# A change to a kernel

A Trainium2 kernel in raw Bass. Each change is traced through the code before it is run; then its result is given, and at the end why.

## The inputs

From the reference program:

~~~python
kernel_name = 'mk_flamingo_gated_d1_seqx_r4_1e13eb'
~~~

The reference program's inputs, by name, type and shape:

~~~text
x: float32 [2, 1024, 256]
ctx_1024: float32 [2, 77, 256]
g_xattn: float32 [1]
g_ffn: float32 [1]
L0_xattn_Wq: float32 [256, 512]
L0_xattn_Wk: float32 [256, 512]
L0_xattn_Wv: float32 [256, 512]
L0_xattn_Wo: float32 [512, 256]
L0_xattn_bo: float32 [256]
L0_ffn_w1: float32 [1024, 256]
L0_ffn_b1: float32 [1024]
L0_ffn_w2: float32 [256, 1024]
L0_ffn_b2: float32 [256]
~~~

## The kernel

This version passes the check below. Parts that the changes do not touch are left out, as marked.

~~~python
from contextlib import ExitStack
import concourse.bass as bass
from concourse import mybir
ALU = mybir.AluOpType
ACT = mybir.ActivationFunctionType
AX = mybir.AxisListType
F32 = mybir.dt.float32
BF16 = mybir.dt.bfloat16
F32R = mybir.dt.float32r
I8 = mybir.dt.int8
P = 128
B, N, D = 2, 1024, 256
M = 77
H, HD = 8, 64
INNER = H * HD
F = 1024
DK = D // P
PAIRS = H // 2
HALF = H // 2 * M
HM = H * M
MP = 2 * M
MW = 80
VW = 2 * MW
HMP = H * MW
MC = HMP // P
FC = F // P
TB = N // P
TILES = B * TB
TP = TILES // 2
SCALE = float(HD) ** -0.5
EPS = 1e-5
AQ, WQ = 16.0, 64.0
WARM = 7
FIRST_OF = tuple(range(0, TILES, 2))
K_LAST = TILES - 4
HEAD0 = 1
WIN = 32
assert HEAD0 + M <= MW and HMP % P == 0 and VW % WIN == 0 and P % WIN == 0
PARTS = ((0, 0), (0, 1), (1, 0))
def flamingo_kernel(nc, x, ctx_in, g_xattn, g_ffn, wq, wk, wv, wo, bo, w1, b1, w2, b2, out):
    x_v = x.rearrange("b (p t) d -> p b t d", p=P)
    out_v = out.rearrange("b (p t) d -> p b t d", p=P)
    with ExitStack() as stack:
        def sb(name, shape, dt=F32):
            return stack.enter_context(nc.sbuf_tensor(name, shape, dt))
        def ps(name, shape):
            return stack.enter_context(nc.psum_tensor(name, shape, F32))
        def sem(name):
            return stack.enter_context(nc.semaphore(name))
# ... lines 50 to 52 left out
        wk_sb = sb("wk_sb", [P, DK, INNER])
        wv_sb = sb("wv_sb", [P, DK, INNER])
# ... lines 55 to 61 left out
        ident = sb("ident", [P, P])
        ident_b = sb("ident_b", [P, P], BF16)
        mhalf = sb("mhalf", [P, 4])
        ctxT = sb("ctxT", [P, DK, MP])
        wqT = sb("wqT", [P, PAIRS, D])
        kT = sb("kT", [P, PAIRS, MP])
        vz = sb("vz", [P, B, PAIRS, VW])
        a_sb = sb("a_sb", [P, 2, B, DK, HM], F32R)
        u_sb = sb("u_sb", [P, 2, B * MC, D], F32R)
        full = sb("full", [P, HM])
        w1q = sb("w1q", [P, FC, D], I8)
        w2q = sb("w2q", [P, DK, F], I8)
        w1T = sb("w1T", [P, DK, F], BF16)
# ... lines 75 to 84 left out
        xn = sb("xn", [P, 2, D])
# ... lines 86 to 100 left out
        sc_ps = ps("sc_ps", [P, 2, 512])
        tr_ps = ps("tr_ps", [P, 1024])
        h_ps = ps("h_ps", [P, 2, 512])
        of_ps = ps("of_ps", [P, 2, 512])
# ... lines 105 to 110 left out
        tr_banks = tr_ps[:, :].rearrange("p (a m) -> p a m", a=2)
# ... lines 112 to 115 left out
        def yT_of(T):
            return yT_last[T] if T in yT_last else yT_ps
        def ffn_of(T):
            return ffn_last[T] if T in ffn_last else ffn_ps
        def head_blocks(z, j, q):
            at = q * (z.shape[3] // 2) + (HEAD0 if z.shape[3] == VW else 0)
            return z[HD * q:HD * q + HD, :, 2 * j:2 * j + 2, at:at + M].rearrange("p b c m -> p c b m")
        def probs_v(T):
            return probs[:, T % 2, :].rearrange("p (h m) -> p h m", m=MW)[:, :, HEAD0:HEAD0 + M]
        def pair_bank(j, q):
            return tr_ps[HD * q:HD * q + HD, 512 * j:512 * j + 2 * MP].rearrange("p (c b m) -> p c b m", c=2, b=B)
        a_banks = {(0, 0): sc_ps[:, :, 0:HALF], (0, 1): of_ps[:, :, 0:HALF],
                   (1, 0): h_ps[:, :, 0:HALF], (1, 1): h_ps[:, :, 0:HALF]}
        def a_of(b, c, part):
            return a_sb[:, part, b, c, :].rearrange("p (a m) -> p a m", a=2)
        def u_of(b, n, part):
            return u_sb[:, part, MC * b + 2 * n:MC * b + min(2 * n + 2, MC), :].rearrange("p c n -> p (c n)")
        u_banks = {(0, 0): h_ps[:, 0, :], (0, 1): h_ps[:, 1, :], (0, 2): ffn_ps,
# ... lines 134 to 136 left out
        wk_in, wq_in, wv_in, wo_in, w1_in, w2_in = (sem(n) for n in (
            "wk_in", "wq_in", "wv_in", "wo_in", "w1_in", "w2_in"))
# ... lines 139 to 142 left out
        k_psum, k_ready = sem("k_psum"), sem("k_ready")
        wqT_psum, wqT_ready = sem("wqT_psum"), sem("wqT_ready")
        a_psum, a_high, a_ready = sem("a_psum"), sem("a_high"), sem("a_ready")
        v_psum, v01_ready, v23_ready = sem("v_psum"), sem("v01_ready"), sem("v23_ready")
        u_psum, u_high, u_ready = sem("u_psum"), sem("u_high"), sem("u_ready")
        tg_ready, bo_high, bo_rows = sem("tg_ready"), sem("bo_high"), sem("bo_rows")
        w1_rounded, w2_rounded, wT_psum, w1T_ready, w2T_ready = (sem(n) for n in (
            "w1_rounded", "w2_rounded", "wT_psum", "w1T_ready", "w2T_ready"))
        b1_step, b1_ready, b2_step, b2_ready = sem("b1_step"), sem("b1_ready"), sem("b2_step"), sem("b2_ready")
        st1_done, mv1_ready, ve1_ready, rstd1_ready = (sem(n) for n in (
            "st1_done", "mv1_ready", "ve1_ready", "rstd1_ready"))
        copied, copied_low = sem("copied"), sem("copied_low")
        xn_first, xn_ready, xT_psum, xT_high, xT_ready = sem("xn_first"), sem("xn_ready"), sem("xT_psum"), sem("xT_high"), sem("xT_ready")
        scores_ready, max_ready, centered, exp_done = sem("scores_ready"), sem("max_ready"), sem("centered"), sem("exp_done")
        den_ready, rden_ready, probs_ready = sem("den_ready"), sem("rden_ready"), sem("probs_ready")
# ... lines 158 to 167 left out
        def live(T):
            return 0 <= T < TILES
# ... lines 170 to 199 left out
        def _(pool):
# ... lines 201 to 207 left out
            def rstd_first(first, end):
                t = slice(first, end)
                pool.wait_ge(mv1_ready, end)
                if first == 0:
                    pool.wait_ge(consts, 2)
                nc.gpsimd.tensor_scalar(ve1[:, t], mv1[:, t, 1], EPS, 1.0, ALU.add, ALU.mult).then_inc(ve1_ready, 1)
                pool.wait_ge(ve1_ready, len([T for T in FIRST_OF if T <= first]))
                nc.gpsimd.tensor_tensor(rstd1[:, t], ve1[:, t], mhalf[:, 0:end - first], ALU.pow).then_inc(rstd1_ready, end - first)
            def softmax_scale(T):
                pool.wait_ge(rden_ready, T + 1)
                nc.gpsimd.tensor_tensor(probs_v(T), probs_v(T), rden[:, T % 2, :].unsqueeze(2).to_broadcast([P, H, M]),
                                        ALU.mult).then_inc(probs_ready, 1)
            def normalise_second(T):
                i = T % 2
                pool.wait_ge(mv2_ready, T + 1)
                nc.gpsimd.tensor_scalar(ve2[:, i, :], mv2[:, i, 1:2], EPS, 1.0 / (AQ * AQ), ALU.add, ALU.mult).then_inc(ve2_ready, 1)
                nc.gpsimd.tensor_scalar(nm2[:, i, :], mv2[:, i, 0:1], -1.0, 1.0, ALU.mult, ALU.mult).then_inc(ve2_ready, 1)
                pool.wait_ge(ve2_ready, 2 * T + 2)
                nc.gpsimd.tensor_tensor(rstd2[:, i, :], ve2[:, i, :], mhalf[:, 0:1], ALU.pow).then_inc(rstd2_ready, 1)
                pool.wait_ge(rstd2_ready, T + 1)
                if T >= 2:
                    pool.wait_ge(yT_psum, T - 1)
                nc.gpsimd.tensor_scalar(yq[:, i, :], x_sb[:, T, :], nm2[:, i, 0:1], rstd2[:, i, 0:1],
                                        ALU.add, ALU.mult).then_inc(yq_ready, 1)
            def a_low(c, n):
                pool.wait_ge(copied, n)
                nc.gpsimd.tensor_tensor(a_sb[:, 1, 1, c, :], full[:, :], a_sb[:, 0, 1, c, :].bitcast(F32),
                                        ALU.subtract).then_inc(copied_low, 1)
            def u_low(n):
                pool.wait_ge(copied, 3)
                nc.gpsimd.tensor_tensor(u_of(1, n, 1), full[:, 0:2 * D], u_of(1, n, 0).bitcast(F32),
                                        ALU.subtract).then_inc(copied_low, 1)
            def bias_rows():
                pool.wait_ge(bo_in, 16)
                pool.wait_ge(u_ready, 1)
                nc.gpsimd.tensor_copy(u_sb[0:1, 0, 0, :], bo_sb[:, :]).then_inc(bo_high, 1)
                pool.wait_ge(bo_high, 1)
                nc.gpsimd.tensor_tensor(u_sb[0:1, 1, 0, :], bo_sb[:, :], u_sb[0:1, 0, 0, :].bitcast(F32),
                                        ALU.subtract).then_inc(bo_rows, 1)
            def bias_rows_again():
                pool.wait_ge(bo_rows, 1)
                pool.wait_ge(u_ready, 4)
                nc.gpsimd.tensor_copy(u_sb[0:1, :, MC, :], u_sb[0:1, :, 0, :].bitcast(F32)).then_inc(bo_rows, 1)
            def hidden_widen(k, n):
                p, half = k // 2, k % 2
                pool.wait_ge(hid_rounded, 2 * k + 1 + n if k <= K_LAST else K_LAST + k + 2)
                c = 4 * half + 2 * n
                nc.gpsimd.tensor_copy(hid[:, p, c:c + 2, :, :].rearrange("p c i r -> p (c i r)"),
                                      hid_q[:, (2 * k + n) % 4, :]).then_inc(hid_ready, 1)
            def hidden_bias():
                pool.wait_ge(b1_in, 16)
                nc.gpsimd.tensor_scalar(b1q[:, :], b1_sb[:, :], WQ, 1.0, ALU.mult, ALU.mult).then_inc(b1_step, 1)
                pool.wait_ge(b1_step, 1)
                nc.gpsimd.tensor_scalar(b1z[:, :], b1q[:, :], AQ / WQ, 1.0, ALU.mult, ALU.mult).then_inc(b1_ready, 1)
            def output_bias():
                pool.wait_ge(b2_in, 16)
                nc.gpsimd.tensor_scalar(b2q[:, :], b2_sb[:, :], WQ, 1.0, ALU.mult, ALU.mult).then_inc(b2_step, 1)
                pool.wait_ge(b2_step, 1)
                pool.wait_ge(tg_ready, 1)
                nc.gpsimd.tensor_scalar(b2_gated[:, :], b2q[:, :], 1.0 / WQ, tg[:, 1:2], ALU.mult, ALU.mult).then_inc(b2_ready, 1)
            def add_bias(T):
                if T == 0:
                    pool.wait_ge(b2_ready, 1)
                pool.wait_ge(yq_ready, T + 1)
                nc.gpsimd.tensor_tensor(x_sb[:, T, :], x_sb[:, T, :], b2_gated[:, :], ALU.add).then_inc(bias_added, 1)
            rstd_first(0, 2)
            rstd_first(2, 4)
            rstd_first(4, 6)
            softmax_scale(0)
            bias_rows()
            hidden_bias()
            output_bias()
            for s in range(TILES):
                if live(s - 1):
                    normalise_second(s - 1)
                if live(s + 1):
                    softmax_scale(s + 1)
                if s in (0, 1):
                    a_low(s, s + 1)
                if s % 2 == 1 and 3 <= s < TILES - 4:
                    rstd_first(s + 3, s + 5)
                if s == 3:
                    u_low(1)
                if s == 5:
                    bias_rows_again()
                if s >= 4:
# ... lines 294 to 303 left out
        def _(act):
            def xT_copy(T):
                act.wait_ge(xT_psum, T + 1)
                nc.scalar.copy(xT[:, T % 2, 0, :, :].rearrange("p c n -> p (c n)"), xT_ps).then_inc(xT_high, 1)
            def minus_centred(T):
                act.wait_ge(mv1_ready, T + 1)
                act.wait_ge(xT_psum, T - 1)
                nc.scalar.activation(xn[:, T % 2, :], x_sb[:, T, :], ACT.Identity, bias=mv1[:, T, 0:1],
                                     scale=-1.0).then_inc(xn_ready, 1)
            def exponentials(T):
                act.wait_ge(rstd1_ready, T + 1)
                act.wait_ge(centered, T + 1)
                nc.scalar.activation(probs_v(T), probs_v(T), ACT.Exp, scale=rstd1[:, T:T + 1]).then_inc(exp_done, 1)
            def a_copy(b, c):
                act.wait_ge(a_psum, DK * b + c + 1)
                nc.scalar.copy(a_of(b, c, 0), a_banks[b, c]).then_inc(a_high, 1)
            def u_copy(b, n):
                act.wait_ge(u_psum, 3 * b + n + 1)
                nc.scalar.copy(u_of(b, n, 0), u_banks[b, n]).then_inc(u_high, 1)
            def pT_copy(T):
                act.wait_ge(pT_psum, T + 1)
                nc.scalar.copy(pT[:, T % 2, 0, :], pT_ps).then_inc(pT_high, 1)
            def hidden_round(k, n):
                p, half = k // 2, k % 2
                act.wait_ge(hid_psum, 2 * k + n + 1)
                if k == K_LAST + 2:
                    act.wait_ge(hid_ready_dve, 1)
                elif k == K_LAST + 3:
                    act.wait_ge(hid_ready, 2 * K_LAST + 1)
                elif k >= 2:
                    act.wait_ge(hid_ready, 2 * k + n - 3)
# ... lines 335 to 339 left out
            def rowsT_second(T):
                act.wait_ge(yT_psum, T + 1)
                nc.scalar.copy(x2T[:, T // 2, :, T % 2, :],
                               yT_of(T).bitcast(I8).rearrange("p (r c) -> p c r", c=DK)).then_inc(x2T_ready, 1)
            def round_weights(w_in, w_sb, w_q, done):
                act.wait_ge(w_in, 16)
                src, dst = w_sb[:, :, :].rearrange("p a b -> p (a b)"), w_q[:, :, :].rearrange("p a b -> p (a b)")
                for h in range(2):
                    nc.scalar.activation(dst[:, 1024 * h:1024 * h + 1024], src[:, 1024 * h:1024 * h + 1024], ACT.Copy,
                                         scale=WQ).then_inc(done, 1)
            def w1T_copy():
                act.wait_ge(wT_psum, 1)
                src = wT_ps.bitcast(I8).rearrange("p (n c) -> p c n", c=DK)
                for c in range(DK):
                    nc.scalar.activation(w1T[:, c, :], src[:, c, :], ACT.Copy, scale=1 / WQ).then_inc(w1T_ready, 1)
            def w2T_copy():
# ... lines 356 to 358 left out
                for e in range(2):
                    nc.scalar.activation(dst[:, e, :, :], src[:, e, :, :], ACT.Copy, scale=1 / (WQ * AQ)).then_inc(w2T_ready, 1)
            act.dma_start(ctx_sb[:, 1, :], ctx_in[1, :, :]).then_inc(ctx_in_sb, 16)
            act.wait_ge(ctxT_psum, 1)
            nc.scalar.copy(ctxT[:, :, :].rearrange("p c n -> p (c n)"), sc_ps[:, 0, 0:DK * MP]).then_inc(ctxT_ready, 1)
            for j in range(2):
                act.wait_ge(k_psum, j + 1)
                nc.scalar.copy(kT[:, 2 * j:2 * j + 2, :].rearrange("p c m -> p (c m)"),
                               tr_ps[:, 512 * j:512 * j + 2 * MP]).then_inc(k_ready, 1)
            for j in range(2):
                act.wait_ge(wqT_psum, j + 1)
                nc.scalar.activation(wqT[:, 2 * j:2 * j + 2, :].rearrange("p c n -> p (c n)"), h_ps[:, j, :], ACT.Copy,
                                     scale=-SCALE).then_inc(wqT_ready, 1)
            a_copy(0, 0)
            a_copy(0, 1)
            act.wait_ge(xT_psum, 2)
            nc.scalar.copy(xT[:, :, 0, :, :].rearrange("p i c n -> p i (c n)"),
                           h_ps[:, 0, :].rearrange("p (i n) -> p i n", i=2)).then_inc(xT_high, 2)
            act.wait_ge(vz_zero, 1)
            act.wait_ge(v_psum, 1)
            for q in range(2):
                nc.scalar.copy(head_blocks(vz, 0, q), pair_bank(0, q)).then_inc(v01_ready, 1)
            minus_centred(2)
            minus_centred(3)
            act.wait_ge(v_psum, 2)
            for q in range(2):
                nc.scalar.copy(head_blocks(vz, 1, q), pair_bank(0, q)).then_inc(v23_ready, 1)
            xT_copy(2)
            exponentials(0)
            minus_centred(4)
            act.wait_ge(g_in, 32)
            nc.scalar.activation(tg[:, :], g_sb[:, :], ACT.Tanh).then_inc(tg_ready, 1)
            u_copy(0, 0)
            u_copy(0, 1)
            u_copy(0, 2)
            for s in range(TILES):
                if s == 0:
                    pT_copy(0)
                    xT_copy(3)
                if live(s + 1):
                    exponentials(s + 1)
                if s > 0:
                    pT_copy(s)
                if live(s + 3) and s > 0:
                    xT_copy(s + 3)
                if live(s + 4) and s > 0:
                    minus_centred(s + 4)
                if s == 0:
                    a_copy(1, 0)
                    nc.scalar.copy(full[:, :].rearrange("p (a m) -> p a m", a=2), a_banks[1, 0]).then_inc(copied, 1)
                    round_weights(w1_in, w1_sb, w1q, w1_rounded)
                if s == 1:
                    a_copy(1, 1)
                    act.wait_ge(copied_low, 1)
                    nc.scalar.copy(full[:, :].rearrange("p (a m) -> p a m", a=2), a_banks[1, 1]).then_inc(copied, 1)
                    w1T_copy()
                if s == 3:
                    u_copy(1, 0)
                    u_copy(1, 1)
                    act.wait_ge(copied_low, 2)
                    nc.scalar.copy(full[:, 0:2 * D], u_banks[1, 1]).then_inc(copied, 1)
                    u_copy(1, 2)
                if s == 4:
                    act.wait_ge(b1_ready, 1)
                if s >= 4:
                    hidden_round(s - 4, 0)
# ... lines 425 to 440 left out
        def _(dve):
# ... lines 442 to 447 left out
            def stats_first(first, end):
                dve.wait_ge(x_in[min(first, TB) // 2], 16)
                for T in range(first, end):
                    nc.vector.bn_stats(st1[:, T, :], x_sb[:, T, :]).then_inc(st1_done, 1)
                for T in range(first, end):
                    dve.wait_ge(st1_done, T + 1)
                    nc.vector.bn_aggr(mv1[:, T, :], st1[:, T, :]).then_inc(mv1_ready, 1)
            def center(T):
                i = T % 2
                dve.wait_ge(scores_ready, T + 1)
                nc.vector.tensor_reduce(mx[:, i, :].rearrange("p (a h) -> p a h", a=2), sc_v, AX.X,
                                        ALU.max).then_inc(max_ready, 1)
                dve.wait_ge(max_ready, T + 1)
                if T >= 2:
                    dve.wait_ge(pT_psum, T - 1)
                nc.vector.tensor_tensor(probs_v(T).rearrange("p (h a) m -> p a h m", a=2), sc_v,
                                        mx[:, i, :].rearrange("p (a h) -> p a h", a=2).unsqueeze(3)
                                        .to_broadcast([P, 2, H // 2, M]), ALU.subtract).then_inc(centered, 1)
            def denominators(T):
                i = T % 2
                dve.wait_ge(exp_done, T + 1)
                nc.vector.tensor_reduce(den[:, i, :], probs_v(T), AX.X,
                                        ALU.add).then_inc(den_ready, 1)
                dve.wait_ge(den_ready, T + 1)
                nc.vector.reciprocal(rden[:, i, :], den[:, i, :]).then_inc(rden_ready, 1)
            def a_low(b, c):
                dve.wait_ge(a_high, DK * b + c + 1)
                nc.vector.tensor_tensor(a_of(b, c, 1), a_banks[b, c], a_of(b, c, 0).bitcast(F32), ALU.subtract).then_inc(a_ready, 1)
            def u_low(b, n):
                dve.wait_ge(u_high, 3 * b + n + 1)
                nc.vector.tensor_tensor(u_of(b, n, 1), u_banks[b, n], u_of(b, n, 0).bitcast(F32), ALU.subtract).then_inc(u_ready, 1)
            def rowsT_low(T):
                i = T % 2
                dve.wait_ge(xT_high, T + 1)
                nc.vector.tensor_tensor(xT[:, i, 1, :, :].rearrange("p c n -> p (c n)"), xT_ps,
                                        xT[:, i, 0, :, :].rearrange("p c n -> p (c n)").bitcast(F32),
                                        ALU.subtract).then_inc(xT_ready, 1)
            def probsT_low(T):
                dve.wait_ge(pT_high, T + 1)
                if live(T + 3):
                    dve.wait_ge(xT_high, T + 4)
                nc.vector.tensor_tensor(pT[:, T % 2, 1, :], pT_ps, pT[:, T % 2, 0, :].bitcast(F32),
                                        ALU.subtract).then_inc(pT_low, 1)
            def residual(T):
                dve.wait_ge(attn_psum, T + 1)
                nc.vector.scalar_tensor_tensor(out=x_sb[:, T, :], in0=attn_ps, scalar=tg[:, 0:1], in1=x_sb[:, T, :],
                                               op0=ALU.mult, op1=ALU.add).then_inc(x1_ready, 1)
            def stats_second(T):
                dve.wait_ge(x1_ready, T + 1)
                nc.vector.bn_stats(st2[:, T % 2, :], x_sb[:, T, :]).then_inc(st2_done, 1)
                dve.wait_ge(st2_done, T + 1)
                nc.vector.bn_aggr(mv2[:, T % 2, :], st2[:, T % 2, :]).then_inc(mv2_ready, 1)
            def result(T):
                dve.wait_ge(bias_added, T + 1)
                dve.wait_ge(ffn_psum, T + 1)
                nc.vector.scalar_tensor_tensor(out=x_sb[:, T, :], in0=ffn_of(T), scalar=tg[:, 1:2], in1=x_sb[:, T, :],
                                               op0=ALU.mult, op1=ALU.add).then_inc(result_ready, 1)
# ... lines 505 to 515 left out
            def hidden_widen(k, n):
                if k == K_LAST:
                    dve.wait_ge(hid_rounded, 2 * k + n + 1)
                else:
                    dve.wait_ge(hid_rounded_dve, k - K_LAST)
                c = 4 * (k % 2) + 2 * n
                nc.vector.tensor_copy(hid[:, k // 2, c:c + 2, :, :].rearrange("p c i r -> p (c i r)"),
                                      hid_q[:, (2 * k + n) % 4, :]).then_inc(hid_ready_dve, 1)
            stats_first(0, 2)
            for T in range(2):
                dve.wait_ge(mv1_ready, T + 1)
                nc.vector.tensor_scalar(xn[:, T, :], x_sb[:, T, :], mv1[:, T, 0:1], -1.0, ALU.subtract,
                                        ALU.mult).then_inc(xn_first, 1)
            a_low(0, 0)
            a_low(0, 1)
            dve.wait_ge(xT_high, 2)
            nc.vector.tensor_tensor(xT[:, :, 1, :, :].rearrange("p i c n -> p i (c n)"),
                                    h_ps[:, 0, :].rearrange("p (i n) -> p i n", i=2),
                                    xT[:, :, 0, :, :].rearrange("p i c n -> p i (c n)").bitcast(F32),
                                    ALU.subtract).then_inc(xT_ready, 2)
            stats_first(2, 4)
            center(0)
            stats_first(4, 6)
            rowsT_low(2)
            denominators(0)
            center(1)
            u_low(0, 0)
            u_low(0, 1)
            u_low(0, 2)
            dve.wait_ge(tg_ready, 1)
            for s in range(TILES):
                if live(s - 1):
                    residual(s - 1)
                    stats_second(s - 1)
                if live(s + 1) and s > 0:
                    denominators(s + 1)
                probsT_low(s)
                if live(s + 3):
                    rowsT_low(s + 3)
                if s == 0:
                    denominators(1)
                if s in (3, 4):
                    u_low(1, 2 * (s - 3))
                if live(s - 6):
                    result(s - 6)
                if 1 <= s and live(s + 5):
# ... lines 562 to 580 left out
        def _(pe):
            def warm_up(cols):
                nc.tensor.matmul(of_ps[:, 1, 0:cols], nc.const_aps.tensor(1.0, [P, P], BF16),
                                 nc.const_aps.tensor(1.0, [P, cols], BF16), start=True, stop=True)
            def keysT(w, done, pairs, bank):
                for j in pairs:
                    at = 512 * bank + MP * (j % 2)
                    for c in range(DK):
                        ins = nc.tensor.matmul(tr_ps[:, at:at + MP], w[:, c, P * j:P * j + P], ctxT[:, c, :],
                                               start=(c == 0), stop=(c == DK - 1))
                ins.then_inc(done, 1)
            def score_weights(b, c, pairs):
                for j in pairs:
                    for q in range(2):
                        rows = slice(HD * q, HD * q + HD)
                        ins = nc.tensor.matmul(a_banks[b, c][:, q, M * j:M * j + M], wqT[rows, j, P * c:P * c + P],
                                               kT[rows, j, M * b:M * b + M], start=True, stop=True, tile_position=(HD * q, 0))
                if PAIRS - 1 in pairs:
                    ins.then_inc(a_psum, 1)
            def output_weights(b):
                for g in range(HMP // WIN):
                    j, col = g // (VW // WIN), WIN * (g % (VW // WIN))
                    c, row = g // (P // WIN), WIN * (g % (P // WIN))
                    if (b, j, col) == (0, 2, 0):
                        pe.wait_ge(v23_ready, 2)
                    dst = u_banks[b, c // 2][:, D * (c % 2):D * (c % 2) + D]
                    ins = nc.tensor.matmul(dst[row:row + WIN, :], vz[:, b, j, col:col + WIN], wo_sb[:, j, :],
                                           start=True, stop=True, tile_position=(0, row))
                    if row + WIN == P and (c % 2 == 1 or c == MC - 1):
                        ins.then_inc(u_psum, 1)
            def probsT_read(T):
                pe.wait_ge(pT_low, T + 1)
            def rowsT(T):
                pe.wait_ge(xn_ready, T - 1)
                pe.wait_ge(xT_ready, T)
                if T >= 4:
                    probsT_read(T - 4)
                for c in range(DK):
                    ins = nc.tensor.transpose(xT_ps[:, P * c:P * c + P], xn[:, T % 2, P * c:P * c + P], ident[:, :])
                ins.then_inc(xT_psum, 1)
            def scores(T):
                pe.wait_ge(xT_high, T + 1)
                if T >= 1:
                    pe.wait_ge(centered, T)
                if T == TB:
                    pe.wait_ge(copied_low, DK)
                for p, q in PARTS:
                    if q == 1 and T == 0:
                        pe.wait_ge(a_ready, 2)
                    if p == 1:
                        pe.wait_ge(xT_ready, T + 1)
                    for c in range(DK):
                        for a in range(2):
                            first, last = (c, p, q) == (0, *PARTS[0]), (c, p, q) == (DK - 1, *PARTS[-1])
                            ins = nc.tensor.matmul(sc_ps[:, a, 0:HALF], xT[:, T % 2, p, c, :],
                                                   a_sb[:, q, T // TB, c, HALF * a:HALF * a + HALF], start=first, stop=last)
                ins.then_inc(scores_ready, 1)
            def probsT(T):
                pe.wait_ge(probs_ready, T + 1)
                if T > 0:
                    probsT_read(T - 1)
                else:
                    pe.wait_ge(pad_set, 6)
                pe.wait_ge(xT_ready, min(T + 3, TILES))
                for c in range(MC):
                    ins = nc.tensor.transpose(pT_ps[:, P * c:P * c + P], probs[:, T % 2, P * c:P * c + P], ident[:, :])
                ins.then_inc(pT_psum, 1)
            def attend(T):
# ... lines 649 to 653 left out
                if T == 0:
                    pe.wait_ge(u_ready, 3)
                    pe.wait_ge(bo_rows, 1)
                if T == TB:
                    pe.wait_ge(u_ready, 5)
                    pe.wait_ge(bo_rows, 2)
                    pe.wait_ge(copied_low, DK + 1)
                for p, q in PARTS:
                    if p == 1:
                        pe.wait_ge(pT_low, T + 1)
# ... lines 664 to 668 left out
            def quantisedT(T):
                pe.wait_ge(yq_ready, T + 1)
                pe.wait_ge(x1_ready, min(T + 2, TILES))
                ins = nc.tensor.transpose(yT_of(T).bitcast(BF16), yq[:, T % 2, :].bitcast(BF16), ident_b[:, :])
                ins.then_inc(yT_psum, 1)
            def hidden(k):
                p, half = k // 2, k % 2
                pe.wait_ge(x2T_ready, 2 * p + 2)
                if k == 0:
                    pe.wait_ge(w1T_ready, 2)
                    pe.wait_ge(u_ready, 4)
                    pe.wait_ge(copied, 3)
                for n in range(2):
                    if k > K_LAST + 1:
                        pe.wait_ge(*((hid_rounded, K_LAST + k + 1) if n == 0 else (hid_rounded_dve, k - K_LAST - 1)))
                    elif k > 0:
                        pe.wait_ge(hid_rounded, 2 * k + n - 1)
                    for c in range(2):
                        chunk = 4 * half + 2 * n + c
                        for d in range(DK):
                            ins = nc.tensor.matmul(h_ps[:, n, D * c:D * c + D], w1T[:, d, P * chunk:P * chunk + P],
                                                   x2T[:, p, d, :, :].rearrange("p i r -> p (i r)"),
                                                   start=(d == 0), stop=(d == DK - 1))
                    ins.then_inc(hid_psum, 1)
# ... lines 693 to 705 left out
            def ffn_out(T):
                if T == 0:
                    pe.wait_ge(w2T_ready, 2)
                elif T not in ffn_last:
                    pe.wait_ge(result_ready, T)
                ffn_half(T, 0)
                ffn_half(T, 1)
            def weights1T():
                pe.wait_ge(w1_rounded, 2)
                pe.wait_ge(u_ready, 3)
                pe.wait_ge(consts, 1)
                for n in range(FC):
                    ins = nc.tensor.transpose(wT_ps.bitcast(BF16)[:, P * n:P * n + P], w1q[:, n, :].bitcast(BF16), ident_b[:, :])
                ins.then_inc(wT_psum, 1)
            def weights2T():
                pe.wait_ge(w2_rounded, 2)
                pe.wait_ge(u_ready, 5)
                for q in range(4):
                    for o in range(DK):
                        n = DK * q + o
                        ins = nc.tensor.transpose(wT_ps.bitcast(BF16)[:, P * n:P * n + P],
                                                  w2q[:, o, D * q:D * q + D].bitcast(BF16), ident_b[:, :])
                ins.then_inc(wT_psum, 1)
# ... lines 729 to 738 left out
            warm_up(256)
            pe.wait_ge(wk_in, 16)
            pe.wait_ge(ctxT_ready, 1)
            keysT(wk_sb, k_psum, (0, 1), 0)
            keysT(wk_sb, k_psum, (2, 3), 1)
            pe.wait_ge(wq_in, 16)
            for j in range(PAIRS):
                for c in range(DK):
# ... lines 747 to 750 left out
            for j in range(2):
                pe.wait_ge(wqT_ready, j + 1)
                pe.wait_ge(k_ready, j + 1)
                for c in range(DK):
                    score_weights(0, c, (2 * j, 2 * j + 1))
            for T in range(2):
                pe.wait_ge(xn_first, T + 1)
                for c in range(DK):
                    ins = nc.tensor.transpose(h_ps[:, 0, D * T + P * c:D * T + P * c + P], xn[:, T, P * c:P * c + P], ident[:, :])
                ins.then_inc(xT_psum, 1)
            pe.wait_ge(wv_in, 16)
            keysT(wv_sb, v_psum, (0, 1), 0)
            pe.wait_ge(a_high, 2)
            pe.wait_ge(a_ready, 1)
            scores(0)
            pe.wait_ge(v01_ready, 2)
            keysT(wv_sb, v_psum, (2, 3), 0)
            rowsT(2)
            scores(1)
            pe.wait_ge(wo_in, 16)
            output_weights(0)
            for s in range(TILES):
                if live(s + 3):
                    rowsT(s + 3)
                probsT(s)
                if s == 1:
                    weights1T()
                    pe.wait_ge(copied, 1)
                    score_weights(1, 1, range(PAIRS))
                if s == 3:
                    pe.wait_ge(copied, 2)
                    pe.wait_ge(w1T_ready, 2)
                    output_weights(1)
                if s >= 4:
                    hidden(s - 4)
                if s == 5:
# ... lines 787 to 790 left out
                    ffn_out(s - 6)
                if live(s + 2):
                    scores(s + 2)
                if s == 0:
                    pe.wait_ge(u_ready, 2)
                    score_weights(1, 0, range(PAIRS))
                attend(s)
            hidden(K_LAST)
            quantisedT(TILES - 2)
# ... lines 800 to 813 left out
_INS = ['x', 'ctx_1024', 'g_xattn', 'g_ffn', 'L0_xattn_Wq', 'L0_xattn_Wk', 'L0_xattn_Wv', 'L0_xattn_Wo', 'L0_xattn_bo',
        'L0_ffn_w1', 'L0_ffn_b1', 'L0_ffn_w2', 'L0_ffn_b2']
_OUTS = [((2, 1024, 256), 'float32')]
def kernel(**inputs):
# ... lines 818 to 823 left out
    for name in _INS:
        a = _np.ascontiguousarray(inputs[name])
        arrays[f"in_{name}_dram"] = a
        args.append(nc.dram_tensor(f"in_{name}_dram", a.shape, _mybir.dt.from_np(a.dtype), kind="ExternalInput").ap())
    for i, (shape, dtype) in enumerate(_OUTS):
        dt = _mybir.dt.from_np(_np.dtype(dtype))
        args.append(nc.dram_tensor(f"out_{i}_dram", shape, dt, kind="ExternalOutput").ap())
# ... lines 831 to 835 left out
~~~

## The check

Each version is built for the chip and then run in the instruction-level simulator with its race detector on. The run must end, and the outputs must be finite and agree with the reference within bounds. A version can fail by a data race, a semaphore race, a deadlock, NaN or inf, wrong values, a read of memory that it has not written, or a refusal by the build. The simulator fills memory that was never written with NaN and refuses most reads of bytes that still belong to an earlier tile.

## Change 1, to the kernel above

~~~diff
--- before.py
+++ after.py
@@ -68,7 +68,8 @@
         vz = sb("vz", [P, B, PAIRS, VW])
         a_sb = sb("a_sb", [P, 2, B, DK, HM], F32R)
         u_sb = sb("u_sb", [P, 2, B * MC, D], F32R)
-        full = sb("full", [P, HM])
+        a1_whole = sb("a1_whole", [P, DK, HM])
+        u1_whole = sb("u1_whole", [P, 2, 2 * D])
         w1q = sb("w1q", [P, FC, D], I8)
         w2q = sb("w2q", [P, DK, F], I8)
         w1T = sb("w1T", [P, DK, F], BF16)
@@ -122,12 +123,15 @@
             return z[HD * q:HD * q + HD, :, 2 * j:2 * j + 2, at:at + M].rearrange("p b c m -> p c b m")
         def probs_v(T):
             return probs[:, T % 2, :].rearrange("p (h m) -> p h m", m=MW)[:, :, HEAD0:HEAD0 + M]
+        v_banks = of_ps[:, 1, 0:2 * MP], tr_ps[:, 0:2 * MP]
         def pair_bank(j, q):
-            return tr_ps[HD * q:HD * q + HD, 512 * j:512 * j + 2 * MP].rearrange("p (c b m) -> p c b m", c=2, b=B)
-        a_banks = {(0, 0): sc_ps[:, :, 0:HALF], (0, 1): of_ps[:, :, 0:HALF],
-                   (1, 0): h_ps[:, :, 0:HALF], (1, 1): h_ps[:, :, 0:HALF]}
-        def a_of(b, c, part):
-            return a_sb[:, part, b, c, :].rearrange("p (a m) -> p a m", a=2)
+            return v_banks[j][HD * q:HD * q + HD, :].rearrange("p (c b m) -> p c b m", c=2, b=B)
+        a_banks = {(0, 0): sc_ps, (1, 0): of_ps, (0, 1): tr_banks, (1, 1): h_ps}
+        def a_psum_of(c, half, b):
+            return a_banks[c, half][:, :, 0:2 * MP].rearrange("p q (j b m) -> p q j b m", j=2, b=B)[:, :, :, b, :]
+        def a_part(a, half):
+            return a.rearrange("p (q j m) -> p q j m", q=2, m=M)[:, :, 2 * half:2 * half + 2, :]
+        a_units = ((0, 0), (1, 0), (0, 1), (1, 1))
         def u_of(b, n, part):
             return u_sb[:, part, MC * b + 2 * n:MC * b + min(2 * n + 2, MC), :].rearrange("p c n -> p (c n)")
         u_banks = {(0, 0): h_ps[:, 0, :], (0, 1): h_ps[:, 1, :], (0, 2): ffn_ps,
@@ -143,6 +147,8 @@
         k_psum, k_ready = sem("k_psum"), sem("k_ready")
         wqT_psum, wqT_ready = sem("wqT_psum"), sem("wqT_ready")
         a_psum, a_high, a_ready = sem("a_psum"), sem("a_high"), sem("a_ready")
+        a1_copied, a1_high, a1_low = sem("a1_copied"), sem("a1_high"), sem("a1_low")
+        u1_copied, u1_low = sem("u1_copied"), sem("u1_low")
         v_psum, v01_ready, v23_ready = sem("v_psum"), sem("v01_ready"), sem("v23_ready")
         u_psum, u_high, u_ready = sem("u_psum"), sem("u_high"), sem("u_ready")
         tg_ready, bo_high, bo_rows = sem("tg_ready"), sem("bo_high"), sem("bo_rows")
@@ -151,7 +157,6 @@
         b1_step, b1_ready, b2_step, b2_ready = sem("b1_step"), sem("b1_ready"), sem("b2_step"), sem("b2_ready")
         st1_done, mv1_ready, ve1_ready, rstd1_ready = (sem(n) for n in (
             "st1_done", "mv1_ready", "ve1_ready", "rstd1_ready"))
-        copied, copied_low = sem("copied"), sem("copied_low")
         xn_first, xn_ready, xT_psum, xT_high, xT_ready = sem("xn_first"), sem("xn_ready"), sem("xT_psum"), sem("xT_high"), sem("xT_ready")
         scores_ready, max_ready, centered, exp_done = sem("scores_ready"), sem("max_ready"), sem("centered"), sem("exp_done")
         den_ready, rden_ready, probs_ready = sem("den_ready"), sem("rden_ready"), sem("probs_ready")
@@ -229,14 +234,17 @@
                     pool.wait_ge(yT_psum, T - 1)
                 nc.gpsimd.tensor_scalar(yq[:, i, :], x_sb[:, T, :], nm2[:, i, 0:1], rstd2[:, i, 0:1],
                                         ALU.add, ALU.mult).then_inc(yq_ready, 1)
-            def a_low(c, n):
-                pool.wait_ge(copied, n)
-                nc.gpsimd.tensor_tensor(a_sb[:, 1, 1, c, :], full[:, :], a_sb[:, 0, 1, c, :].bitcast(F32),
-                                        ALU.subtract).then_inc(copied_low, 1)
+            def a1_parts(c):
+                pool.wait_ge(a1_copied, 3 + c)
+                nc.gpsimd.tensor_copy(a_sb[:, 0, 1, c, :], a1_whole[:, c, :]).then_inc(a1_high, 1)
+                pool.wait_ge(a1_high, c + 1)
+                nc.gpsimd.tensor_tensor(a_sb[:, 1, 1, c, :], a1_whole[:, c, :], a_sb[:, 0, 1, c, :].bitcast(F32),
+                                        ALU.subtract).then_inc(a1_low, 1)
             def u_low(n):
-                pool.wait_ge(copied, 3)
-                nc.gpsimd.tensor_tensor(u_of(1, n, 1), full[:, 0:2 * D], u_of(1, n, 0).bitcast(F32),
-                                        ALU.subtract).then_inc(copied_low, 1)
+                pool.wait_ge(u_high, 4 + n)
+                pool.wait_ge(u1_copied, n + 1)
+                nc.gpsimd.tensor_tensor(u_of(1, n, 1), u1_whole[:, n, :], u_of(1, n, 0).bitcast(F32),
+                                        ALU.subtract).then_inc(u1_low, 1)
             def bias_rows():
                 pool.wait_ge(bo_in, 16)
                 pool.wait_ge(u_ready, 1)
@@ -246,7 +254,7 @@
                                         ALU.subtract).then_inc(bo_rows, 1)
             def bias_rows_again():
                 pool.wait_ge(bo_rows, 1)
-                pool.wait_ge(u_ready, 4)
+                pool.wait_ge(u1_low, 1)
                 nc.gpsimd.tensor_copy(u_sb[0:1, :, MC, :], u_sb[0:1, :, 0, :].bitcast(F32)).then_inc(bo_rows, 1)
             def hidden_widen(k, n):
                 p, half = k // 2, k % 2
@@ -271,6 +279,7 @@
                 pool.wait_ge(yq_ready, T + 1)
                 nc.gpsimd.tensor_tensor(x_sb[:, T, :], x_sb[:, T, :], b2_gated[:, :], ALU.add).then_inc(bias_added, 1)
             rstd_first(0, 2)
+            a1_parts(0)
             rstd_first(2, 4)
             rstd_first(4, 6)
             softmax_scale(0)
@@ -282,12 +291,12 @@
                     normalise_second(s - 1)
                 if live(s + 1):
                     softmax_scale(s + 1)
-                if s in (0, 1):
-                    a_low(s, s + 1)
+                if s == 0:
+                    a1_parts(1)
                 if s % 2 == 1 and 3 <= s < TILES - 4:
                     rstd_first(s + 3, s + 5)
-                if s == 3:
-                    u_low(1)
+                if s in (2, 3):
+                    u_low(s - 2)
                 if s == 5:
                     bias_rows_again()
                 if s >= 4:
@@ -314,9 +323,17 @@
                 act.wait_ge(rstd1_ready, T + 1)
                 act.wait_ge(centered, T + 1)
                 nc.scalar.activation(probs_v(T), probs_v(T), ACT.Exp, scale=rstd1[:, T:T + 1]).then_inc(exp_done, 1)
-            def a_copy(b, c):
-                act.wait_ge(a_psum, DK * b + c + 1)
-                nc.scalar.copy(a_of(b, c, 0), a_banks[b, c]).then_inc(a_high, 1)
+            def a_copy(n):
+                c, half = a_units[n]
+                act.wait_ge(a_psum, n + 1)
+                nc.scalar.copy(a_part(a_sb[:, 0, 0, c, :], half), a_psum_of(c, half, 0)).then_inc(a_high, 1)
+            def a1_copy(n):
+                c, half = a_units[n]
+                act.wait_ge(a_psum, n + 1)
+                nc.scalar.copy(a_part(a1_whole[:, c, :], half), a_psum_of(c, half, 1)).then_inc(a1_copied, 1)
+            def u1_copy(n):
+                act.wait_ge(u_psum, 4 + n)
+                nc.scalar.copy(u1_whole[:, n, :], u_banks[1, n]).then_inc(u1_copied, 1)
             def u_copy(b, n):
                 act.wait_ge(u_psum, 3 * b + n + 1)
                 nc.scalar.copy(u_of(b, n, 0), u_banks[b, n]).then_inc(u_high, 1)
@@ -369,11 +386,17 @@
                 act.wait_ge(wqT_psum, j + 1)
                 nc.scalar.activation(wqT[:, 2 * j:2 * j + 2, :].rearrange("p c n -> p (c n)"), h_ps[:, j, :], ACT.Copy,
                                      scale=-SCALE).then_inc(wqT_ready, 1)
-            a_copy(0, 0)
-            a_copy(0, 1)
+            a_copy(0)
+            a1_copy(0)
+            a_copy(1)
+            a1_copy(1)
+            a_copy(2)
+            a_copy(3)
             act.wait_ge(xT_psum, 2)
             nc.scalar.copy(xT[:, :, 0, :, :].rearrange("p i c n -> p i (c n)"),
-                           h_ps[:, 0, :].rearrange("p (i n) -> p i n", i=2)).then_inc(xT_high, 2)
+                           of_ps[:, 0, :].rearrange("p (i n) -> p i n", i=2)).then_inc(xT_high, 2)
+            a1_copy(2)
+            a1_copy(3)
             act.wait_ge(vz_zero, 1)
             act.wait_ge(v_psum, 1)
             for q in range(2):
@@ -382,41 +405,31 @@
             minus_centred(3)
             act.wait_ge(v_psum, 2)
             for q in range(2):
-                nc.scalar.copy(head_blocks(vz, 1, q), pair_bank(0, q)).then_inc(v23_ready, 1)
+                nc.scalar.copy(head_blocks(vz, 1, q), pair_bank(1, q)).then_inc(v23_ready, 1)
+            exponentials(0)
             xT_copy(2)
-            exponentials(0)
+            u_copy(0, 0)
+            u_copy(0, 1)
+            u_copy(0, 2)
             minus_centred(4)
             act.wait_ge(g_in, 32)
             nc.scalar.activation(tg[:, :], g_sb[:, :], ACT.Tanh).then_inc(tg_ready, 1)
-            u_copy(0, 0)
-            u_copy(0, 1)
-            u_copy(0, 2)
             for s in range(TILES):
-                if s == 0:
-                    pT_copy(0)
-                    xT_copy(3)
                 if live(s + 1):
                     exponentials(s + 1)
-                if s > 0:
-                    pT_copy(s)
-                if live(s + 3) and s > 0:
+                pT_copy(s)
+                if live(s + 3):
                     xT_copy(s + 3)
                 if live(s + 4) and s > 0:
                     minus_centred(s + 4)
                 if s == 0:
-                    a_copy(1, 0)
-                    nc.scalar.copy(full[:, :].rearrange("p (a m) -> p a m", a=2), a_banks[1, 0]).then_inc(copied, 1)
                     round_weights(w1_in, w1_sb, w1q, w1_rounded)
                 if s == 1:
-                    a_copy(1, 1)
-                    act.wait_ge(copied_low, 1)
-                    nc.scalar.copy(full[:, :].rearrange("p (a m) -> p a m", a=2), a_banks[1, 1]).then_inc(copied, 1)
                     w1T_copy()
+                if s in (1, 2):
+                    u_copy(1, s - 1)
+                    u1_copy(s - 1)
                 if s == 3:
-                    u_copy(1, 0)
-                    u_copy(1, 1)
-                    act.wait_ge(copied_low, 2)
-                    nc.scalar.copy(full[:, 0:2 * D], u_banks[1, 1]).then_inc(copied, 1)
                     u_copy(1, 2)
                 if s == 4:
                     act.wait_ge(b1_ready, 1)
@@ -470,9 +483,11 @@
                                         ALU.add).then_inc(den_ready, 1)
                 dve.wait_ge(den_ready, T + 1)
                 nc.vector.reciprocal(rden[:, i, :], den[:, i, :]).then_inc(rden_ready, 1)
-            def a_low(b, c):
-                dve.wait_ge(a_high, DK * b + c + 1)
-                nc.vector.tensor_tensor(a_of(b, c, 1), a_banks[b, c], a_of(b, c, 0).bitcast(F32), ALU.subtract).then_inc(a_ready, 1)
+            def a_low(n):
+                c, half = a_units[n]
+                dve.wait_ge(a_high, n + 1)
+                nc.vector.tensor_tensor(a_part(a_sb[:, 1, 0, c, :], half), a_psum_of(c, half, 0),
+                                        a_part(a_sb[:, 0, 0, c, :], half).bitcast(F32), ALU.subtract).then_inc(a_ready, 1)
             def u_low(b, n):
                 dve.wait_ge(u_high, 3 * b + n + 1)
                 nc.vector.tensor_tensor(u_of(b, n, 1), u_banks[b, n], u_of(b, n, 0).bitcast(F32), ALU.subtract).then_inc(u_ready, 1)
@@ -526,11 +541,11 @@
                 dve.wait_ge(mv1_ready, T + 1)
                 nc.vector.tensor_scalar(xn[:, T, :], x_sb[:, T, :], mv1[:, T, 0:1], -1.0, ALU.subtract,
                                         ALU.mult).then_inc(xn_first, 1)
-            a_low(0, 0)
-            a_low(0, 1)
+            for n in range(len(a_units)):
+                a_low(n)
             dve.wait_ge(xT_high, 2)
             nc.vector.tensor_tensor(xT[:, :, 1, :, :].rearrange("p i c n -> p i (c n)"),
-                                    h_ps[:, 0, :].rearrange("p (i n) -> p i n", i=2),
+                                    of_ps[:, 0, :].rearrange("p (i n) -> p i n", i=2),
                                     xT[:, :, 0, :, :].rearrange("p i c n -> p i (c n)").bitcast(F32),
                                     ALU.subtract).then_inc(xT_ready, 2)
             stats_first(2, 4)
@@ -538,24 +553,22 @@
             stats_first(4, 6)
             rowsT_low(2)
             denominators(0)
-            center(1)
             u_low(0, 0)
             u_low(0, 1)
+            center(1)
             u_low(0, 2)
             dve.wait_ge(tg_ready, 1)
             for s in range(TILES):
                 if live(s - 1):
                     residual(s - 1)
                     stats_second(s - 1)
-                if live(s + 1) and s > 0:
+                if live(s + 1):
                     denominators(s + 1)
                 probsT_low(s)
                 if live(s + 3):
                     rowsT_low(s + 3)
-                if s == 0:
-                    denominators(1)
-                if s in (3, 4):
-                    u_low(1, 2 * (s - 3))
+                if s == 4:
+                    u_low(1, 2)
                 if live(s - 6):
                     result(s - 6)
                 if 1 <= s and live(s + 5):
@@ -584,21 +597,20 @@
                                  nc.const_aps.tensor(1.0, [P, cols], BF16), start=True, stop=True)
             def keysT(w, done, pairs, bank):
                 for j in pairs:
-                    at = 512 * bank + MP * (j % 2)
+                    at = MP * (j % 2)
                     for c in range(DK):
-                        ins = nc.tensor.matmul(tr_ps[:, at:at + MP], w[:, c, P * j:P * j + P], ctxT[:, c, :],
+                        ins = nc.tensor.matmul(bank[:, at:at + MP], w[:, c, P * j:P * j + P], ctxT[:, c, :],
                                                start=(c == 0), stop=(c == DK - 1))
                 ins.then_inc(done, 1)
-            def score_weights(b, c, pairs):
-                for j in pairs:
+            def score_weights(c, half):
+                for j in range(2 * half, 2 * half + 2):
                     for q in range(2):
-                        rows = slice(HD * q, HD * q + HD)
-                        ins = nc.tensor.matmul(a_banks[b, c][:, q, M * j:M * j + M], wqT[rows, j, P * c:P * c + P],
-                                               kT[rows, j, M * b:M * b + M], start=True, stop=True, tile_position=(HD * q, 0))
-                if PAIRS - 1 in pairs:
-                    ins.then_inc(a_psum, 1)
-            def output_weights(b):
-                for g in range(HMP // WIN):
+                        rows, at = slice(HD * q, HD * q + HD), MP * (j % 2)
+                        ins = nc.tensor.matmul(a_banks[c, half][:, q, at:at + MP], wqT[rows, j, P * c:P * c + P],
+                                               kT[rows, j, :], start=True, stop=True, tile_position=(HD * q, 0))
+                ins.then_inc(a_psum, 1)
+            def output_weights(b, groups):
+                for g in range(8 * groups[0], min(8 * groups[-1] + 8, HMP // WIN)):
                     j, col = g // (VW // WIN), WIN * (g % (VW // WIN))
                     c, row = g // (P // WIN), WIN * (g % (P // WIN))
                     if (b, j, col) == (0, 2, 0):
@@ -623,10 +635,11 @@
                 if T >= 1:
                     pe.wait_ge(centered, T)
                 if T == TB:
-                    pe.wait_ge(copied_low, DK)
+                    pe.wait_ge(a1_high, DK)
+                    pe.wait_ge(a1_low, DK)
                 for p, q in PARTS:
                     if q == 1 and T == 0:
-                        pe.wait_ge(a_ready, 2)
+                        pe.wait_ge(a_ready, len(a_units))
                     if p == 1:
                         pe.wait_ge(xT_ready, T + 1)
                     for c in range(DK):
@@ -655,9 +668,9 @@
                     pe.wait_ge(u_ready, 3)
                     pe.wait_ge(bo_rows, 1)
                 if T == TB:
-                    pe.wait_ge(u_ready, 5)
+                    pe.wait_ge(u_ready, 4)
+                    pe.wait_ge(u1_low, 2)
                     pe.wait_ge(bo_rows, 2)
-                    pe.wait_ge(copied_low, DK + 1)
                 for p, q in PARTS:
                     if p == 1:
                         pe.wait_ge(pT_low, T + 1)
@@ -676,8 +689,8 @@
                 pe.wait_ge(x2T_ready, 2 * p + 2)
                 if k == 0:
                     pe.wait_ge(w1T_ready, 2)
-                    pe.wait_ge(u_ready, 4)
-                    pe.wait_ge(copied, 3)
+                    pe.wait_ge(u_high, 5)
+                    pe.wait_ge(u1_copied, 2)
                 for n in range(2):
                     if k > K_LAST + 1:
                         pe.wait_ge(*((hid_rounded, K_LAST + k + 1) if n == 0 else (hid_rounded_dve, k - K_LAST - 1)))
@@ -719,7 +732,7 @@
                 ins.then_inc(wT_psum, 1)
             def weights2T():
                 pe.wait_ge(w2_rounded, 2)
-                pe.wait_ge(u_ready, 5)
+                pe.wait_ge(u_ready, 4)
                 for q in range(4):
                     for o in range(DK):
                         n = DK * q + o
@@ -739,8 +752,8 @@
             warm_up(256)
             pe.wait_ge(wk_in, 16)
             pe.wait_ge(ctxT_ready, 1)
-            keysT(wk_sb, k_psum, (0, 1), 0)
-            keysT(wk_sb, k_psum, (2, 3), 1)
+            keysT(wk_sb, k_psum, (0, 1), tr_ps[:, 0:2 * MP])
+            keysT(wk_sb, k_psum, (2, 3), tr_ps[:, 512:512 + 2 * MP])
             pe.wait_ge(wq_in, 16)
             for j in range(PAIRS):
                 for c in range(DK):
@@ -752,35 +765,36 @@
                 pe.wait_ge(wqT_ready, j + 1)
                 pe.wait_ge(k_ready, j + 1)
                 for c in range(DK):
-                    score_weights(0, c, (2 * j, 2 * j + 1))
+                    score_weights(c, j)
+            pe.wait_ge(a_ready, 2)
+            pe.wait_ge(a1_copied, 2)
             for T in range(2):
                 pe.wait_ge(xn_first, T + 1)
                 for c in range(DK):
-                    ins = nc.tensor.transpose(h_ps[:, 0, D * T + P * c:D * T + P * c + P], xn[:, T, P * c:P * c + P], ident[:, :])
+                    ins = nc.tensor.transpose(of_ps[:, 0, D * T + P * c:D * T + P * c + P], xn[:, T, P * c:P * c + P], ident[:, :])
                 ins.then_inc(xT_psum, 1)
             pe.wait_ge(wv_in, 16)
-            keysT(wv_sb, v_psum, (0, 1), 0)
-            pe.wait_ge(a_high, 2)
-            pe.wait_ge(a_ready, 1)
+            keysT(wv_sb, v_psum, (0, 1), v_banks[0])
+            pe.wait_ge(a_high, len(a_units))
             scores(0)
+            pe.wait_ge(a1_copied, 3)
+            keysT(wv_sb, v_psum, (2, 3), v_banks[1])
+            rowsT(2)
+            pe.wait_ge(wo_in, 16)
             pe.wait_ge(v01_ready, 2)
-            keysT(wv_sb, v_psum, (2, 3), 0)
-            rowsT(2)
+            pe.wait_ge(a1_copied, 4)
+            output_weights(0, (0, 1, 2))
             scores(1)
-            pe.wait_ge(wo_in, 16)
-            output_weights(0)
             for s in range(TILES):
                 if live(s + 3):
                     rowsT(s + 3)
                 probsT(s)
                 if s == 1:
                     weights1T()
-                    pe.wait_ge(copied, 1)
-                    score_weights(1, 1, range(PAIRS))
                 if s == 3:
-                    pe.wait_ge(copied, 2)
                     pe.wait_ge(w1T_ready, 2)
-                    output_weights(1)
+                if s in (1, 2, 3):
+                    output_weights(1, (s - 1,))
                 if s >= 4:
                     hidden(s - 4)
                 if s == 5:
@@ -791,9 +805,6 @@
                     ffn_out(s - 6)
                 if live(s + 2):
                     scores(s + 2)
-                if s == 0:
-                    pe.wait_ge(u_ready, 2)
-                    score_weights(1, 0, range(PAIRS))
                 attend(s)
             hidden(K_LAST)
             quantisedT(TILES - 2)
~~~

### Trace

1. Hunks in order.
 - `full` goes; `a1_whole` [P,2,616] and `u1_whole` [P,2,512] arrive.
 - `v_banks` are `of_ps` bank 1 and `tr_ps` bank 0.
 - `a_banks` is keyed (c, half): `sc_ps`, `of_ps`, `tr_banks`, `h_ps`, both banks of each.
 - `copied`/`copied_low` go; `a1_copied`, `a1_high`, `a1_low`, `u1_copied`, `u1_low` come.
 - Pool: `a1_parts`, new `u_low`, `bias_rows_again` wait.
 - ACT: four `a_copy`, four `a1_copy`, `u1_copy`; first transposes read `of_ps` bank 0; copies reordered.
 - DVE: `a_low(n)` over four units; `u_low(0,*)`, `center(1)`, `denominators(1)` reordered.
 - PE: `score_weights(c, half)` for both batches at once, `output_weights(b, groups)`, new waits, `scores(1)` moved later.

2. Indices. HALF=308, HM=616, MP=154. `score_weights` writes `[:, q, at:at+MP]` with at = 0 or 154, so 308 columns per bank. `a_psum_of` splits them as (j b m) and picks b; `a_part` places j at 2*half and 2*half+1 in (q j m). This is the old head order. Row tiles q=0 and q=1 write different banks. PE runs (0,0),(1,0),(0,1),(1,1), which is `a_units`, so a_psum = n+1 names unit n.

3. Are the four PSUM pairs free before the writes? `sc_ps`: the ctxT copy ended at `ctxT_ready`. `of_ps`: only PE warm-up is shown. `tr_banks`: the j=1 turn waits `k_ready` 2. `h_ps`: it waits `wqT_ready` 2. Free.

4. The first transposes go to `of_ps` bank 0. PE waits `a_ready` 2 and `a1_copied` 2. `a_low(1)` itself waited a_high 2, so `a_copy(1)`, `a_low(1)` and `a1_copy(1)` have all read. `scores(0)` overwrites `sc_ps`, covered by the same waits. V for pairs 2,3 goes into `tr_ps` bank 0 after `a_ready` 4 (inside `scores(0)`) and `a1_copied` 3. `output_weights(0, ...)` into `h_ps` follows `a_ready` 4 and `a1_copied` 4; its `of_ps` target follows `v01_ready` 2 and `xT_ready` 2. Every overwrite by PE is ordered after its readers.

5. Semaphore counts. `a1_parts(0)` waits a1_copied 3: units (0,0),(1,0),(0,1), so c=0 is whole. `a1_parts(1)` waits 4. Its subtract waits `a1_high` c+1. `scores(8)` waits a1_high 2 and a1_low 2. `u_high` reaches 3, then 4, 5, 6 at s=1,2,3; Pool's `u_low(0)` waits 4 and u1_copied 1, `u_low(1)` 5 and 2. `u_ready` ends at 4, which weights2T and attend(8) wait for. `bias_rows_again` waits u1_low 1, which implies u_high 4, before overwriting row 0. Consistent.

6. Does the reorder deadlock? ACT: a_copy 0..3, then xT_psum 2, which needs a_ready 2, a1_copied 2 and xn_first 2; all come earlier on their queues. PE's a1_copied 3 and 4 follow the xT copy. `output_weights(0)` stops at g=10 for v23_ready 2, which ACT gives before `exponentials(0)`. `exponentials(0)` needs centered 1 and rstd1_ready 1; Pool gave the latter before `a1_parts(0)`. DVE `u_low(0,0)` needs u_high 1, given after `xT_copy(2)`. At s=0 `denominators(1)` needs exp_done 2, and `exponentials(1)` comes before `pT_copy(0)`. No cycle.

7. `output_weights(1, ...)` by groups: g 0-7, 8-15, 16-19, so u_psum 4, 5, 6. At s=1 group 0 starts right after weights1T, without `w1T_ready`. Does it hit `wT_ps`? The u_banks[1,*] and `wT_ps` lines are left out. `hidden(0)`, which writes `h_ps`, waits for readers of units (1,0) and (1,1), and weights2T waits for (1,2). That suggests groups 0 and 1 use `h_ps` and group 2 the wT bank, the latter still behind `w1T_ready` 2. No fault is shown. `h_ps` was freed by u_ready 3 in attend(0).

8. Legality and space. Pool reads only SBUF in the new ops. Each new operand has at most three free dims, and fp32 matmul N is 154. Growth is 4928+4096-2464 = 6560 bytes per partition; the total cannot be formed from the printed lines.

9. Bank sharing between engines, unit 0. ACT: `a_copy(0)` increments a_high to 1 and goes straight to `a1_copy(0)`, whose only wait is `act.wait_ge(a_psum, n + 1)`, already met. DVE: `a_low(0)` waits `a_high` 1 and then reads `a_psum_of(c, half, 0)`, also `sc_ps`. So ACT reads b=1 columns 77-153 and 231-307 of both `sc_ps` banks, while DVE reads b=0 columns 0-76 and 154-230 of the same banks on all partitions. Does any line order them? `a1_copied` is waited for by PE and Pool only; `a_ready` by PE only. None.

10. Do disjoint reads matter? The Trainium skill's PSUM page says any two different engines on one bank and quadrant at once raise `PSUM_COLLISION`, ScalarE read with VectorE read included, even at disjoint columns, and such reads mostly return wrong data. The earlier code kept such reads apart: both copies of `a_banks[1, 0]` were on ACT with Pool subtracting from SBUF, and `probsT_low` waits `xT_high` T+4 although it reads none of that xT.

11. The others: `a1_copy(1)` against `a_low(1)` on `of_ps` is the same pattern. `a1_copy(2)` and `a1_copy(3)` come after the xT copy, yet xT_psum 2 implies only a_ready 2, so `a_low(2)` on `tr_banks` and `a_low(3)` on `h_ps` stay unordered with them. `u1_copy` has no DVE partner, so it is clean. Unit 0 is likely to overlap in time too.

12. Weighing. Data dependences, counts and queue order hold throughout. The one hole is the ACT/DVE pair on one bank, met first at unit 0 in `sc_ps`. The remaining doubt is whether the detector counts two reads as a bank conflict; if it does not, the version should pass. attend, ffn_half, hidden_round, kernel and w2T_copy are partly left out and are not judged. Forecast: a PSUM bank conflict between `a1_copy(0)` and `a_low(0)`.

Verdict before the run: it fails with a data race (chance of passing: 42 in 100).

### Result

The version failed with a data race.

~~~text
PsumBankConflict: PSUM bank conflict (core 0): DVE READ(sc_ps) and the earlier Activation READ(sc_ps) both use PSUM bank 0, partitions 0-31, and nothing orders them: the earlier instruction is Activation instruction #8 and engine DVE is only synchronized with Activation instructions through #7.
Prior Instruction I-423 : ACT TensorCopy wait:S[a_psum]>=1 out=[dt.float32@a1_whole_set:[[1232, 128], [308, 2], [1, 154]]] in=[dt.float32@sc_ps_set+77:[[1024, 128], [512, 2], [154, 2], [1, 77]]]  update:S[a1_copied]++1
Current Instruction I-791 : DVE TensorTensor wait:S[a_high]>=1 out=[dt.float32r@a_sb_set+2464:[[4928, 128], [308, 2], [1, 154]]] in=[dt.float32@sc_ps_set:[[1024, 128], [512, 2], [154, 2], [1, 77]], dt.float32@a_sb_set:[[4928, 128], [308, 2], [1, 154]]] op=AluOpType.subtract  update:S[a_ready]++1
~~~

## Trying a fix

Steps 9 and 11 found it: I-423 is `a1_copy(0)`, Activation #8; DVE, synchronized through #7 by `a_high` 1, runs I-791, `a_low(0)`, on `sc_ps` bank 0. All four units need order; making `a1_copy(n)` wait for `a_ready` n + 1 covers each in one place.

~~~diff
--- before.py
+++ after.py
@@ -329,4 +329,5 @@
                 nc.scalar.copy(a_part(a_sb[:, 0, 0, c, :], half), a_psum_of(c, half, 0)).then_inc(a_high, 1)
             def a1_copy(n):
+                act.wait_ge(a_ready, n + 1)
                 c, half = a_units[n]
                 act.wait_ge(a_psum, n + 1)
~~~

DVE's nth subtract raises `a_ready` to n + 1, so each batch-1 copy follows the other engine's read of its banks. The subtracts need only `a_high`, and `a_copy(n)` always precedes `a1_copy(n)`, so no wait cycle forms. No count or space changes. The remaining risk is a second bank conflict hidden by the first, likeliest where `ffn_ps`, `wT_ps` or `u_banks[1, n]` rest on left-out lines. Chance of passing: 85 in 100.

The patched version passed the check.

The patched version was not run on a chip. The patch cures the fault: DVE's read now completes before ACT reads the same banks. It gives up an overlap, since `a_copy(1)`, which stands behind `a1_copy(0)` on ACT as it did before the patch, now also comes after `a_low(0)`, which reads other banks. Another place to mend is `a_low(n)`, with a wait for `a1_copied` n + 1; that form is untried.

## Why change 1 failed

The message shows the rule that decides the case: two engines may not use one bank and quadrant when nothing orders them, and reads of disjoint columns are no exception; the Trainium skill's PSUM page bars such use at the same time. Before the change, ACT read each batch 0 score-weight result once, ahead of `a_high`, and both reads of each batch 1 score-weight result were on ACT.

A run on a chip would be harmed wherever the two reads overlap. Not run there.

The trace in hindsight. The forecast was right. Steps 9 and 10 decided it and hold: step 9 names the pair and finds no line that orders it, and step 10 gives the rule. The result settles the doubt of step 12: the checker does count two reads. Step 11 names the same gap for the other three units; no run shows those pairs failing, and the patched version orders all four with one wait. Step 7's banks for the three groups and step 4's `of_ps` target for `output_weights(0, ...)` are guesses, since the batch 1 entries of `u_banks` and the definition of `ffn_ps` are left out; step 11's remark on `u1_copy` leans on the same lines.

To carry over. When a change lets two engines work in one PSUM bank, check that semaphores order their accesses wherever these share the bank and a quadrant, read against read included, even where the columns are disjoint.
